# A change to a kernel

A Trainium2 kernel in Tile for eight cores. Each change is traced through the code before it is run; then its result is given, and at the end why.

## The inputs

From the reference program:

~~~python
kernel_name = 'mk_seq_preln_d1_jaxref_r4_d5dede'
_drawn_inputs = setup_float32
def setup_float32(seed: int=0):
    np.random.seed(seed)
    _w = jnp.asarray
    def _L0_attn_setup():
        import math
        import jax, jax.numpy as jnp
        import numpy as np
        D_MODEL = 256
        N_HEADS = 16
        HEAD_DIM = D_MODEL // N_HEADS
        B, L = (1, 1024)
        def _slopes(n_heads):
            ratio = 2.0 ** (-8.0 / n_heads)
            return jnp.asarray([ratio ** (i + 1) for i in range(n_heads)], dtype=jnp.float32)
        key = jax.random.key(0)
        ks = jax.random.split(key, 5)
        scale = 1.0 / math.sqrt(D_MODEL)
        return {'x': jax.random.normal(ks[0], (B, L, D_MODEL), dtype=jnp.float32), 'q_w': jax.random.normal(ks[1], (D_MODEL, D_MODEL), dtype=jnp.float32) * scale, 'k_w': jax.random.normal(ks[2], (D_MODEL, D_MODEL), dtype=jnp.float32) * scale, 'v_w': jax.random.normal(ks[3], (D_MODEL, D_MODEL), dtype=jnp.float32) * scale, 'o_w': jax.random.normal(ks[4], (D_MODEL, D_MODEL), dtype=jnp.float32) * scale}
    _L0_attn_in = _L0_attn_setup()
    def _L0_ffn_setup():
        import jax, jax.numpy as jnp
        import numpy as np
        B, S, D, F, E = (8, 256, 256, 1024, 8)
        EPS = 1e-05
        key = jax.random.key(0)
        ks = jax.random.split(key, 4)
        s = 0.02
        return {'input_features': jax.random.normal(ks[0], (B, S, D), jnp.float32), 'centroids': jax.random.normal(ks[1], (E, D), jnp.float32) * 0.1, 'ln_g': jnp.ones((E, D), jnp.float32), 'ln_b': jnp.zeros((E, D), jnp.float32), 'w1': jax.random.normal(ks[2], (E, D, F), jnp.float32) * s, 'b1': jnp.zeros((E, F), jnp.float32), 'w2': jax.random.normal(ks[3], (E, F, D), jnp.float32) * s, 'b2': jnp.zeros((E, D), jnp.float32)}
    _L0_ffn_in = _L0_ffn_setup()
    _d = {'L0_attn_x': _L0_attn_in['x'], 'L0_attn_q_w': _L0_attn_in['q_w'], 'L0_attn_k_w': _L0_attn_in['k_w'], 'L0_attn_v_w': _L0_attn_in['v_w'], 'L0_attn_o_w': _L0_attn_in['o_w'], 'L0_ffn_centroids': _L0_ffn_in['centroids'], 'L0_ffn_ln_g': _L0_ffn_in['ln_g'], 'L0_ffn_ln_b': _L0_ffn_in['ln_b'], 'L0_ffn_w1': _L0_ffn_in['w1'], 'L0_ffn_b1': _L0_ffn_in['b1'], 'L0_ffn_w2': _L0_ffn_in['w2'], 'L0_ffn_b2': _L0_ffn_in['b2']}
    _x0 = _d['L0_attn_x']
    _d['L0_attn_x'] = jax.random.normal(jax.random.fold_in(jax.random.key(0), 1), (4, 1024, 256), dtype=_x0.dtype)
    del _x0
    return _d
def setup_float32(seed=0):
    import zlib
    import numpy as np
    out = dict(_drawn_inputs(seed))
    spreads = {'L0_ffn_ln_g': (1.0, 0.6),
     'L0_ffn_ln_b': (0.0, 0.8),
     'L0_ffn_b1': (0.0, 0.41),
     'L0_ffn_b2': (0.0, 0.1)}
    factors = {}
    for name, (base, spread) in spreads.items():
        noise = np.random.default_rng([zlib.crc32(name.encode()), seed]).standard_normal(out[name].shape)
        drawn = base * np.exp(spread * noise) if base else spread * noise
        out[name] = jnp.asarray(drawn.astype(out[name].dtype))
    for name, factor in factors.items():
        out[name] = (out[name] * factor).astype(out[name].dtype)
    return out
def setup_inputs():
    return {k: jnp.asarray(v).astype(jnp.bfloat16) for k, v in setup_float32(0).items()}
~~~

## The kernel

This version passes the check below. Lines that stand in the diff are not repeated here, as marked.

~~~python
import numpy as np
import ml_dtypes
import concourse.bass as bass
import concourse.tile as tile
from concourse import mybir
BF = mybir.dt.bfloat16
F32 = mybir.dt.float32
I16 = mybir.dt.int16
U32 = mybir.dt.uint32
A = mybir.ActivationFunctionType
OP = mybir.AluOpType
AX = mybir.AxisListType
EPS = 1e-5
SEGS = ((0, 2), (2, 4))
NH = 16
CAP = 64
def input_shard_spec():
    return {"L0_attn_x": (("core_a", "core_b"), None, None)}
def _bf(a):
    return np.asarray(a, dtype=np.float32).astype(ml_dtypes.bfloat16)
def _const_tables():
    ident = np.eye(128, dtype=np.float32)
    upper = np.triu(np.ones((128, 128), np.float32), 1)
    ones = np.ones((128, 128), np.float32)
    base = np.tile(np.arange(8, dtype=np.float32) * (CAP / 128.0), (128, 2))
    kaux = np.zeros((128, 1024), np.float32)
    k = np.arange(1024)
    for i in range(4):
        kaux[32 * i + 16] = (k // 128) * 128
        kaux[32 * i + 17] = (k // 128) * 128
        kaux[32 * i + 18] = k % 128
        kaux[32 * i + 19] = k % 128
        kaux[32 * i + 20] = 1.0
    ratio = 2.0 ** (-8.0 / NH)
    j = np.arange(512)
    qaux = np.zeros((128, 4, 512), np.float32)
    for h in range(NH):
        s = np.float32(4.0 * ratio ** (h + 1))
        hi = np.float32(_bf(s))
        lo = np.float32(_bf(s - hi))
        r = 32 * (h % 4)
        qaux[r + 16, h // 4] = hi
        qaux[r + 17, h // 4] = lo
        qaux[r + 18, h // 4] = hi
        qaux[r + 19, h // 4] = lo
        qaux[r + 20, h // 4] = -s * (2 * j + 64)
    main = np.concatenate([ident, upper, ones, base], axis=1)
    aux = np.concatenate([kaux, qaux.reshape(128, 2048)], axis=1)
    kl = np.arange(128)[:, None]
    jj = np.arange(64)[None, :]
    mask = np.stack([(kl <= 2 * jj + c).astype(np.float32) for c in range(2)])
    iota = np.tile(np.arange(8 * CAP, dtype=np.int16), (128, 1))
    return _bf(main), _bf(aux), _bf(mask), iota
def kernel(tc, ins, outs):
    nc = tc.nc
    V, S, T, G = nc.vector, nc.scalar, nc.tensor, nc.gpsimd
    x = ins["L0_attn_x"]
    out = outs[0]
    main_np, aux_np, mask_np, iota_np = _const_tables()
    main_d = nc.inline_tensor(main_np, name="c_main")
    aux_d = nc.inline_tensor(aux_np, name="c_aux")
    mask_d = nc.inline_tensor(mask_np, name="c_mask")
    iota_d = nc.inline_tensor(iota_np, name="c_iota")
    S.preload_act_table_set("natural_log_exp_and_others")
    par_t = T.snap(T.partition_id() % 2)
    par_s = nc.sync.snap(nc.sync.partition_id() % 2)
    with (
        tc.tile_pool(name="cst", bufs=1) as cp,
# ... lines 69 to 77 stand in the diff
        nc.scalar.dma_start(xt[:, 2:4], xr[:, 2:4])
        wqn = cp.tile([128, 2, 256], BF, name="wqn")
        wkn = cp.tile([128, 2, 256], BF, name="wkn")
        wv = cp.tile([128, 2, 256], BF, name="wv")
        cm = cp.tile([128, main_np.shape[1]], BF, name="cm")
        nc.sync.dma_start(cm[:], main_d[:, :])
        nc.scalar.dma_start(wkn[:], ins["L0_attn_k_w"].rearrange("(a p) n -> p a n", p=128))
        nc.sync.dma_start(wqn[:], ins["L0_attn_q_w"].rearrange("(a p) n -> p a n", p=128))
        nc.scalar.dma_start(wv[:], ins["L0_attn_v_w"].rearrange("(a p) n -> p a n", p=128))
        nc.sync.dma_start(xt[:, 4:8], xr[:, 4:8])
        ca = cp.tile([128, 3072], BF, name="ca")
        nc.sync.dma_start(ca[:], aux_d[:, :])
        mask = cp.tile([128, 64], BF, name="mask")
        nc.sync.dma_start(mask[:], mask_d[bass.ds(par_s, 1)].rearrange("c p j -> p (c j)"))
        xo = cp.tile([128, 4, 256], BF, name="xo")
        nc.sync.dma_start(xo[:], x[0].rearrange("(n p c) d -> p n c d", p=128, c=2)[:, :, bass.ds(par_s, 1), :].rearrange("p n c d -> p n (c d)"))
        ow = cp.tile([128, 2, 256], BF, name="ow")
        nc.sync.dma_start(ow[:], ins["L0_attn_o_w"].rearrange("(a p) n -> p a n", p=128))
        cent = cp.tile([8, 256], BF, name="cent")
        nc.sync.dma_start(cent[:], ins["L0_ffn_centroids"][:, :])
        gb = cp.tile([8, 2, 256], BF, name="gb")
        nc.sync.dma_start(gb[:, 0], ins["L0_ffn_ln_g"][:, :])
        nc.sync.dma_start(gb[:, 1], ins["L0_ffn_ln_b"][:, :])
        b1n = cp.tile([64, 128], BF, name="b1n")
        nc.sync.dma_start(b1n[:], ins["L0_ffn_b1"].rearrange("e (a p) -> (e a) p", p=128))
        iota = cp.tile([128, 8 * CAP], I16, name="iota")
        nc.sync.dma_start(iota[:], iota_d[:, :])
        b2r = cp.tile([128, 4, 256], BF, name="b2r")
        for hf in range(2):
            src = ins["L0_ffn_b2"].rearrange("(s h) d -> h s d", h=2)[hf : hf + 1]
            nc.sync.dma_start(b2r[64 * hf : 64 * hf + 64], src.broadcast_to([64, 4, 256]))
        w1 = cp.tile([128, 8, 2, 1024], BF, name="w1")
        w2 = cp.tile([128, 8, 8, 256], BF, name="w2")
        for e in range(0, 8, 2):
            nc.sync.dma_start(w1[:, e : e + 2], ins["L0_ffn_w1"][e : e + 2].rearrange("e (a p) f -> p e a f", p=128))
            nc.sync.dma_start(w2[:, e : e + 2], ins["L0_ffn_w2"][e : e + 2].rearrange("e (a p) d -> p e a d", p=128))
        ident = cm[:, 0:128]
        upper = cm[:, 128:256]
        ones = cm[:, 256:384]
        base2 = cm[:, 384:400]
        kaux = ca[:, 0:1024]
        qaux = ca[:, 1024:3072].rearrange("p (g j) -> p g j", g=4)
        eps = cp.tile([128, 1], F32, name="eps")
        G.memset(eps[:], EPS)
        eps2 = cp.tile([128, 1], F32, name="eps2")
        G.memset(eps2[:], EPS * EPS)
        zer = cp.tile([128, 272], BF, name="zer")
        G.memset(zer[:], 0.0)
        wq = cp.tile([128, 2, 16, 32], BF, name="wq")
        wk = cp.tile([128, 2, 16, 32], BF, name="wk")
        G.memset(wk[:], 0.0)
# ... lines 129 to 135 stand in the diff
            G.memset(pd[:, :, 0:64], 0.0)
            pds.append(pd)
        S.copy(wk[:, :, :, 0:16], wkn[:].rearrange("p a (h r) -> p a h r", r=16))
        S.copy(wq[:, :, :, 0:16], wqn[:].rearrange("p a (h r) -> p a h r", r=16))
        xn = cp.tile([128, 8, 256], BF, name="xn")
# ... lines 141 to 147 stand in the diff
                st = wp.tile([128, 6], F32, name="st")
                V.bn_stats(st[:], xt[:, 4 * hf + n])
# ... lines 150 to 302 stand in the diff
                T.matmul(x1[:, 256:264], lhsT=xoT[:, a, js], rhs=cT[:, 1, a], start=False, stop=False, skip_group_check=True)
# ... lines 304 to 395 stand in the diff
            with tc.collective(replica_groups=[list(range(8))], shared_outs=[ev[:]], sems=1) as ccx:
                (recv,) = ccx.sems
                ccx.remote_dma_broadcast_einops(ev[:], ob[:].rearrange("p c d -> p (c d)"), remote_sem=recv, repeat="R p f -> S p R f")
# ... lines 399 to 411 stand in the diff
~~~

## The check

Each version is built for the chip and then run in the instruction-level simulator with its race detector on. The run must end, and the outputs must be finite and agree with the reference within bounds. A version can fail by a data race, a semaphore race, a deadlock, NaN or inf, wrong values, a read of memory that it has not written, or a refusal by the build. The simulator fills memory that was never written with NaN and refuses most reads of bytes that still belong to an earlier tile. Tile gives a tile its slot at its first write; tiles of one tag take their slots in the order in which the code first writes them, while other ready work may be reordered; a deadlock over slots is found when the kernel is built.

## Change 1, to the kernel above

~~~diff
--- before.py
+++ after.py
@@ -69,9 +69,10 @@
         tc.tile_pool(name="wk", bufs=2) as wp,
         tc.tile_pool(name="ps", bufs=2, space=bass.MemoryType.PSUM) as pp,
     ):
-        def pm(dt=F32):
-            t = pp.tile([128, 512], F32, name="m", tag="m")
-            return t
+        def pm():
+            return pp.tile([128, 512], F32, name="m", tag="m", bufs=1)
+        def pb():
+            return pp.tile([128, 2, 512], F32, name="s", tag="s", bufs=3)
         xt = cp.tile([128, 8, 256], BF, name="xt")
         xr = x[0].rearrange("(n p) d -> p n d", p=128)
         nc.sync.dma_start(xt[:, 0:2], xr[:, 0:2])
@@ -129,7 +130,7 @@
         G.memset(wq[:], 0.0)
         va = cp.tile([128, 8, 16, 17], BF, name="va")
         G.memset(va[:], 1.0)
-        NPD = 4
+        NPD = 8
         pds = []
         for i in range(NPD):
             pd = cp.tile([128, 2, 512], BF, name=f"pd{i}")
@@ -141,7 +142,7 @@
         xnT = cp.tile([128, 2, 1024], BF, name="xnT")
         KT = cp.tile([128, 4, 1024], BF, name="KT")
         QT = cp.tile([128, 4, 512], BF, name="QT")
-        for hf in range(2):
+        def ln(hf):
             mv = wp.tile([128, 4, 2], F32, name="mv")
             rs = wp.tile([128, 4], F32, name="rs")
             for n in range(4):
@@ -150,153 +151,201 @@
                 V.bn_aggr(mv[:, n], st[:])
             S.activation(rs[:], mv[:, :, 1], A.Ln, bias=eps[:])
             S.activation(rs[:], rs[:], A.Exp, scale=-0.5)
-            ptr = pm()
-            pt = ptr[:].bitcast(BF).rearrange("p (a n t) -> p a n t", a=2, n=4)
             for n in range(4):
                 V.tensor_scalar(xn[:, 4 * hf + n], xt[:, 4 * hf + n], mv[:, n, 0:1], rs[:, n : n + 1], OP.subtract, OP.mult)
+        def tr_mm(hf, pt):
+            for n in range(4):
                 for d in range(2):
                     T.transpose(pt[:, d, n], xn[:, 4 * hf + n, 128 * d : 128 * d + 128], ident)
+        def k_mm(hf, g, dst):
             hs = slice(512 * hf, 512 * hf + 512)
+            for d in range(2):
+                T.matmul(dst, lhsT=wk[:, d, 4 * g : 4 * g + 4].rearrange("p h r -> p (h r)"), rhs=xnT[:, d, hs], start=d == 0, stop=d == 1)
+        def q_mm(hf, g2, dst):
+            hs = slice(512 * hf, 512 * hf + 512)
+            for gg in range(2):
+                g = 2 * g2 + gg
+                for d in range(2):
+                    rhs = xnT[:, d, hs].rearrange("p (j c) -> p c j", c=2)[:, bass.ds(par_t, 1), :].rearrange("p c j -> p (c j)")
+                    T.matmul(dst[:, 256 * gg : 256 * gg + 256], lhsT=wq[:, d, 4 * g : 4 * g + 4].rearrange("p h r -> p (h r)"), rhs=rhs, start=d == 0, stop=d == 1)
+        def v_mm(hf, n2, dst):
+            n0 = 4 * hf + 2 * n2
+            for nn in range(2):
+                for d in range(2):
+                    T.matmul(dst[:, 256 * nn : 256 * nn + 256], lhsT=xnT[:, d, 128 * (n0 + nn) : 128 * (n0 + nn) + 128], rhs=wv[:, d], start=d == 0, stop=d == 1)
+        def qkv_head(hf):
+            hs = slice(512 * hf, 512 * hf + 512)
+            js = slice(256 * hf, 256 * hf + 256)
+            pt = pm()[:].bitcast(BF).rearrange("p (a n t) -> p a n t", a=2, n=4)
+            tr_mm(hf, pt)
             V.tensor_copy(xnT[:, 0, hs].rearrange("p (n t) -> p n t", n=4), pt[:, 0])
             S.copy(xnT[:, 1, hs].rearrange("p (n t) -> p n t", n=4), pt[:, 1])
+            for g2 in range(2):
+                pk = pb()
+                for gg in range(2):
+                    k_mm(hf, 2 * g2 + gg, pk[:, gg])
+                V.tensor_tensor(KT[:, 2 * g2 : 2 * g2 + 2, hs], pk[:], kaux[:, hs].unsqueeze(1).broadcast_to([128, 2, 512]), OP.add)
+            pq = pb()
+            for g2 in range(2):
+                q_mm(hf, g2, pq[:, g2])
+            V.tensor_tensor(QT[:, :, js], pq[:].rearrange("p b (g j) -> p (b g) j", g=2), qaux[:, :, js], OP.add)
+            pv = pb()
+            for n2 in range(2):
+                v_mm(hf, n2, pv[:, n2])
+            for n2 in range(2):
+                S.copy(va[:, 4 * hf + 2 * n2 : 4 * hf + 2 * n2 + 2, :, 0:16], pv[:, n2].rearrange("p (n h r) -> p n h r", n=2, h=16))
+        def qkv_gen(hf):
+            hs = slice(512 * hf, 512 * hf + 512)
+            js = slice(256 * hf, 256 * hf + 256)
+            pt = pm()[:].bitcast(BF).rearrange("p (a n t) -> p a n t", a=2, n=4)
+            tr_mm(hf, pt)
+            V.tensor_copy(xnT[:, :, hs].rearrange("p a (n t) -> p a n t", n=4), pt[:])
+            yield 600
             for g in range(4):
                 pk = pm()
-                for d in range(2):
-                    T.matmul(pk[:], lhsT=wk[:, d, 4 * g : 4 * g + 4].rearrange("p h r -> p (h r)"), rhs=xnT[:, d, hs], start=d == 0, stop=d == 1)
+                k_mm(hf, g, pk[:])
                 V.tensor_tensor(KT[:, g, hs], pk[:], kaux[:, hs], OP.add)
-            js = slice(256 * hf, 256 * hf + 256)
+                yield 530
             for g2 in range(2):
                 pq = pm()
-                for gg in range(2):
-                    g = 2 * g2 + gg
-                    for d in range(2):
-                        rhs = xnT[:, d, hs].rearrange("p (j c) -> p c j", c=2)[:, bass.ds(par_t, 1), :].rearrange("p c j -> p (c j)")
-                        T.matmul(pq[:, 256 * gg : 256 * gg + 256], lhsT=wq[:, d, 4 * g : 4 * g + 4].rearrange("p h r -> p (h r)"), rhs=rhs, start=d == 0, stop=d == 1)
+                q_mm(hf, g2, pq[:])
                 V.tensor_tensor(QT[:, 2 * g2 : 2 * g2 + 2, js], pq[:].rearrange("p (g j) -> p g j", g=2), qaux[:, 2 * g2 : 2 * g2 + 2, js], OP.add)
+                yield 530
             for n2 in range(2):
                 pv = pm()
-                n0 = 4 * hf + 2 * n2
-                for nn in range(2):
-                    for d in range(2):
-                        T.matmul(pv[:, 256 * nn : 256 * nn + 256], lhsT=xnT[:, d, 128 * (n0 + nn) : 128 * (n0 + nn) + 128], rhs=wv[:, d], start=d == 0, stop=d == 1)
-                S.copy(va[:, n0 : n0 + 2, :, 0:16], pv[:].rearrange("p (n h r) -> p n h r", n=2, h=16))
+                v_mm(hf, n2, pv[:])
+                V.tensor_copy(va[:, 4 * hf + 2 * n2 : 4 * hf + 2 * n2 + 2, :, 0:16], pv[:].rearrange("p (n h r) -> p n h r", n=2, h=16))
+                yield 530
         xoT = cp.tile([128, 2, 512], BF, name="xoT")
-        ptr = pm()
-        pt = ptr[:].bitcast(BF).rearrange("p (a n t) -> p a n t", a=2, n=4)
-        for n in range(4):
-            for d in range(2):
-                T.transpose(pt[:, d, n], xo[:, n, 128 * d : 128 * d + 128], ident)
-        V.tensor_copy(xoT[:].rearrange("p a (n t) -> p a n t", n=4), pt[:])
-        cmean = cp.tile([8, 1], F32, name="cmean")
-        V.reduce_sum(cmean[:], cent[:], axis=AX.X)
-        V.tensor_scalar_mul(cmean[:], cmean[:], 1.0 / 256.0)
-        cc = cp.tile([8, 256], F32, name="cc")
-        V.tensor_scalar(cc[:], cent[:], cmean[:], None, OP.subtract)
-        chl = cp.tile([8, 2, 256], BF, name="chl")
-        V.tensor_copy(chl[:, 0], cc[:])
-        V.tensor_tensor(chl[:, 1], cc[:], chl[:, 0], OP.subtract)
-        ptr = pm()
-        pt = ptr[:].bitcast(BF)
-        for i in range(2):
-            for d in range(2):
-                T.transpose(pt[:, 16 * i + 8 * d : 16 * i + 8 * d + 8], chl[:, i, 128 * d : 128 * d + 128], ident[0:8, 0:8])
-                T.transpose(pt[:, 32 + 16 * i + 8 * d : 32 + 16 * i + 8 * d + 8], gb[:, i, 128 * d : 128 * d + 128], ident[0:8, 0:8])
-        T.transpose(pt[:, 64:128], b1n[:], ident[0:64, 0:64])
         cT = cp.tile([128, 2, 2, 8], BF, name="cT")
-        V.tensor_copy(cT[:].rearrange("p i d e -> p (i d e)"), pt[:, 0:32])
         gbT = cp.tile([128, 2, 2, 8], F32, name="gbT")
-        V.tensor_copy(gbT[:].rearrange("p i d e -> p (i d e)"), pt[:, 32:64])
         b1T = cp.tile([128, 8, 8], F32, name="b1T")
-        V.tensor_copy(b1T[:].rearrange("p e a -> p (e a)"), pt[:, 64:128])
-        ptr = pm()
-        pt = ptr[:].bitcast(BF).rearrange("p (a n t) -> p a n t", a=2, n=4)
-        for a in range(2):
-            for d in range(2):
-                T.transpose(pt[:, a, d], ow[:, a, 128 * d : 128 * d + 128], ident)
-        owT = cp.tile([128, 2, 2, 128], BF, name="owT")
-        V.tensor_copy(owT[:], pt[:, :, 0:2])
-        poc = pm()
-        for a in range(2):
-            for q, (d, i) in enumerate(((0, 0), (0, 1), (1, 0), (1, 1))):
-                T.matmul(poc[:, 8 * a : 8 * a + 8], lhsT=owT[:, a, d], rhs=cT[:, i, d], start=q == 0, stop=q == 3)
         rO = cp.tile([128, 2, 264], BF, name="rO")
         rX = cp.tile([128, 2, 264], BF, name="rX")
         ocl = cp.tile([128, 2, 8], BF, name="ocl")
-        G.memset(rX[:], 0.0)
-        for a in range(2):
-            V.tensor_copy(rO[:, a, 0:256], ow[:, a])
-            V.tensor_copy(rO[:, a, 256:264], poc[:, 8 * a : 8 * a + 8])
-            V.tensor_tensor(ocl[:, a], poc[:, 8 * a : 8 * a + 8], rO[:, a, 256:264], OP.subtract)
-            G.tensor_copy(rX[:, a, 128 * a : 128 * a + 128], ident)
-            G.tensor_copy(rX[:, a, 256:264], cT[:, 0, a])
-        every = []
+        def pre_gen():
+            cmean = cp.tile([8, 1], F32, name="cmean")
+            V.reduce_sum(cmean[:], cent[:], axis=AX.X)
+            V.tensor_scalar_mul(cmean[:], cmean[:], 1.0 / 256.0)
+            cc = cp.tile([8, 256], F32, name="cc")
+            V.tensor_scalar(cc[:], cent[:], cmean[:], None, OP.subtract)
+            chl = cp.tile([8, 2, 256], BF, name="chl")
+            V.tensor_copy(chl[:, 0], cc[:])
+            V.tensor_tensor(chl[:, 1], cc[:], chl[:, 0], OP.subtract)
+            yield 0
+            pt = pm()[:].bitcast(BF)
+            for i in range(2):
+                for d in range(2):
+                    T.transpose(pt[:, 16 * i + 8 * d : 16 * i + 8 * d + 8], chl[:, i, 128 * d : 128 * d + 128], ident[0:8, 0:8])
+                    T.transpose(pt[:, 32 + 16 * i + 8 * d : 32 + 16 * i + 8 * d + 8], gb[:, i, 128 * d : 128 * d + 128], ident[0:8, 0:8])
+            T.transpose(pt[:, 64:128], b1n[:], ident[0:64, 0:64])
+            V.tensor_copy(cT[:].rearrange("p i d e -> p (i d e)"), pt[:, 0:32])
+            V.tensor_copy(gbT[:].rearrange("p i d e -> p (i d e)"), pt[:, 32:64])
+            V.tensor_copy(b1T[:].rearrange("p e a -> p (e a)"), pt[:, 64:128])
+            yield 400
+            pt = pm()[:].bitcast(BF).rearrange("p (a n t) -> p a n t", a=2, n=4)
+            for a in range(2):
+                for d in range(2):
+                    T.transpose(pt[:, a, d], ow[:, a, 128 * d : 128 * d + 128], ident)
+            owT = cp.tile([128, 2, 2, 128], BF, name="owT")
+            V.tensor_copy(owT[:], pt[:, :, 0:2])
+            yield 300
+            poc = pm()
+            for a in range(2):
+                for q, (d, i) in enumerate(((0, 0), (0, 1), (1, 0), (1, 1))):
+                    T.matmul(poc[:, 8 * a : 8 * a + 8], lhsT=owT[:, a, d], rhs=cT[:, i, d], start=q == 0, stop=q == 3)
+            V.tensor_copy(rO[:, :, 256:264], poc[:, 0:16].rearrange("p (a e) -> p a e", a=2))
+            V.tensor_tensor(ocl[:], poc[:, 0:16].rearrange("p (a e) -> p a e", a=2), rO[:, :, 256:264], OP.subtract)
+            V.tensor_copy(rO[:, :, 0:256], ow[:])
+            V.tensor_copy(rX[:, :, 256:264], cT[:, 0])
+            yield 300
+            pt = pm()[:].bitcast(BF).rearrange("p (a n t) -> p a n t", a=2, n=4)
+            for n in range(4):
+                for d in range(2):
+                    T.transpose(pt[:, d, n], xo[:, n, 128 * d : 128 * d + 128], ident)
+            V.tensor_copy(xoT[:].rearrange("p a (n t) -> p a n t", n=4), pt[:])
+            yield 600
+        accs = {}
+        ons = {}
+        x1s = {}
+        def waves(qc):
+            blocks = list(range(2 * qc))
+            out_ = []
+            for g in range(4):
+                out_.append((qc, g, True, blocks[:2]))
+                rest = blocks[2:]
+                for i in range(0, len(rest), 4):
+                    out_.append((qc, g, False, rest[i : i + 4]))
+            return out_
         state = dict(u=0)
-        def attention(qc):
-            acc = pp.tile([128, 512], F32, name="acc", tag="acc")
-            T.matmul(acc[:, 0:272], lhsT=zer[:, 0:128], rhs=zer[:], start=True, stop=False, skip_group_check=True)
-            av = acc[:, 0:272].rearrange("p (h r) -> p h r", r=17)
+        def s_wave(w):
+            qc, g, diag, blks = w
             j0 = 128 * qc
-            nfull = 2 * qc
-            units = []
-            blocks = list(range(nfull))
-            units.append((True, blocks[:2]))
-            rest = blocks[2:]
-            for i in range(0, len(rest), 4):
-                units.append((False, rest[i : i + 4]))
-            for pair in range(8):
-                g = pair // 2
-                i0 = 2 * (pair % 2)
-                for diag, blks in units:
-                    ps = pp.tile([128, 2, 512], F32, name="s", tag="s")
-                    pieces = []
-                    col = 0
-                    if diag:
-                        pieces.append((2 * qc + 1, j0 + 64, 64, 0))
-                        pieces.append((2 * qc, j0, 128, 64))
-                        col = 192
-                    for kb in blks:
-                        pieces.append((kb, j0, 128, col))
-                        col += 128
-                    for kb, jq, n, c0 in pieces:
-                        for hh in range(2):
-                            rows = slice(32 * (i0 + hh), 32 * (i0 + hh) + 32)
-                            T.matmul(ps[:, hh, c0 : c0 + n], lhsT=KT[rows, g, 128 * kb : 128 * kb + 128], rhs=QT[rows, g, jq : jq + n], start=True, stop=True)
-                    if diag:
-                        pt_ = pds[state["u"] % NPD]
-                        state["u"] += 1
-                        off = 64
-                    else:
-                        pt_ = wp.tile([128, 2, 512], BF, name="pf", bufs=4)
-                        off = 0
-                    S.activation(pt_[:, :, off : off + col], ps[:, :, 0:col], A.Exp, scale=0.25)
-                    if diag:
-                        G.tensor_tensor(
-                            pt_[:, :, 64:192].rearrange("p h (r j) -> p h r j", r=2),
-                            pt_[:, :, 64:192].rearrange("p h (r j) -> p h r j", r=2),
-                            mask[:].unsqueeze(1).unsqueeze(1).broadcast_to([128, 2, 2, 64]),
-                            OP.mult,
-                        )
-                    for hh in range(2):
-                        h = 4 * g + i0 + hh
-                        todo = [(kb, c0 + off) for kb, jq, n, c0 in pieces]
-                        if diag:
-                            todo[0] = (todo[0][0], 0)
-                        for kb, c0 in reversed(todo):
-                            T.matmul(av[:, h], lhsT=pt_[:, hh, c0 : c0 + 128], rhs=va[:, kb, h], start=False, stop=False, skip_group_check=True)
-            return av
-        def project(qc, av):
+            pieces = []
+            col = 0
+            if diag:
+                pieces = [(2 * qc + 1, j0 + 64, 64, 0), (2 * qc, j0, 128, 64)]
+                col = 192
+            for kb in blks:
+                pieces.append((kb, j0, 128, col))
+                col += 128
+            ps = [pb(), pb()]
+            for kb, jq, n, c0 in pieces:
+                for i in range(4):
+                    rows = slice(32 * i, 32 * i + 32)
+                    T.matmul(ps[i // 2][:, i % 2, c0 : c0 + n], lhsT=KT[rows, g, 128 * kb : 128 * kb + 128], rhs=QT[rows, g, jq : jq + n], start=True, stop=True)
+            return dict(w=w, ps=ps, pieces=pieces, col=col)
+        def exp_wave(r):
+            qc, g, diag, blks = r["w"]
+            r["P"] = []
+            for i in range(2):
+                if diag:
+                    pt_ = pds[state["u"] % NPD]
+                    state["u"] += 1
+                    off = 64
+                else:
+                    pt_ = wp.tile([128, 2, 512], BF, name="pf", bufs=6)
+                    off = 0
+                S.activation(pt_[:, :, off : off + r["col"]], r["ps"][i][:, :, 0 : r["col"]], A.Exp, scale=0.25)
+                if diag:
+                    mk = pt_[:, :, 64:192].rearrange("p h (r j) -> p h r j", r=2)
+                    eng = V if (qc == 0 and i == 1) else G
+                    eng.tensor_tensor(mk, mk, mask[:].unsqueeze(1).unsqueeze(1).broadcast_to([128, 2, 2, 64]), OP.mult)
+                r["P"].append(pt_)
+            r["off"] = off
+        def pv_wave(r):
+            qc, g, diag, blks = r["w"]
+            if qc not in accs:
+                acc = pp.tile([128, 512], F32, name="acc", tag="acc", bufs=1)
+                T.matmul(acc[:, 0:272], lhsT=zer[:, 0:128], rhs=zer[:], start=True, stop=False, skip_group_check=True)
+                accs[qc] = acc[:, 0:272].rearrange("p (h r) -> p h r", r=17)
+            av = accs[qc]
+            for i in range(4):
+                h = 4 * g + i
+                todo = [(kb, c0 + r["off"]) for kb, jq, n, c0 in r["pieces"]]
+                if diag:
+                    todo[0] = (todo[0][0], 0)
+                for kb, c0 in reversed(todo):
+                    T.matmul(av[:, h], lhsT=r["P"][i // 2][:, i % 2, c0 : c0 + 128], rhs=va[:, kb, h], start=False, stop=False, skip_group_check=True)
+        def normalize(qc):
+            av = accs[qc]
             rec = wp.tile([128, 16], F32, name="rec")
             V.reciprocal(rec[:], av[:, :, 16])
             on = wp.tile([128, 16, 16], BF, name="on")
             V.tensor_tensor(on[:], av[:, :, 0:16], rec[:].unsqueeze(2).broadcast_to([128, 16, 16]), OP.mult)
-            ptr = pm()
-            pt = ptr[:].bitcast(BF)[:, 0:256].rearrange("p (a t) -> p a t", a=2)
-            onf = on[:].rearrange("p h r -> p (h r)")
+            ons[qc] = on
+        def project_gen(qc, tail):
+            pt = pm()[:].bitcast(BF)[:, 0:256].rearrange("p (a t) -> p a t", a=2)
+            onf = ons[qc][:].rearrange("p h r -> p (h r)")
             for a in range(2):
                 T.transpose(pt[:, a], onf[:, 128 * a : 128 * a + 128], ident)
             oT = wp.tile([128, 2, 128], BF, name="oT")
-            V.tensor_copy(oT[:], pt[:])
-            x1 = pp.tile([128, 512], F32, name="acc", tag="acc")
+            if tail:
+                S.copy(oT[:], pt[:])
+            else:
+                V.tensor_copy(oT[:], pt[:])
+            yield 150
+            x1 = pb()[:, 0] if tail else pm()
             js = slice(128 * qc, 128 * qc + 128)
             for a in range(2):
                 T.matmul(x1[:, 0:264], lhsT=xoT[:, a, js], rhs=rX[:, a], start=a == 0, stop=False, skip_group_check=True)
@@ -304,92 +353,134 @@
             for a in range(2):
                 T.matmul(x1[:, 0:264], lhsT=oT[:, a], rhs=rO[:, a], start=False, stop=False, skip_group_check=True)
                 T.matmul(x1[:, 256:264], lhsT=oT[:, a], rhs=ocl[:, a], start=False, stop=a == 1, skip_group_check=True)
-            return x1
-        def moe(qcs, x1s):
-            nq = len(qcs)
-            mx = wp.tile([128, nq, 8], F32, name="mx")
-            ix = wp.tile([128, nq, 8], U32, name="ix")
-            oh = wp.tile([128, nq, 8], BF, name="oh")
-            mv = wp.tile([128, nq, 2], F32, name="mv2")
-            for c in range(nq):
-                V.max_with_indices(mx[:, c], ix[:, c], x1s[c][:, 256:264])
-                V.tensor_scalar(oh[:, c], iota[:, 0:8], ix[:, c, 0:1], None, OP.is_equal)
-                st = wp.tile([128, 6], F32, name="st2")
-                V.bn_stats(st[:], x1s[c][:, 0:256])
-                V.bn_aggr(mv[:, c], st[:])
-            pr = pm()
+            x1b = wp.tile([128, 264], F32, name="x1b", bufs=4)
+            V.tensor_copy(x1b[:], x1[:, 0:264])
+            x1s[qc] = x1b
+            yield 650
+        mxs = {}
+        def route1(qc, k):
+            if k not in mxs:
+                mx = wp.tile([128, 2, 8], F32, name="mx")
+                ix = wp.tile([128, 2, 8], U32, name="ix")
+                oh = wp.tile([128, 2, 8], BF, name="oh")
+                mv = wp.tile([128, 2, 2], F32, name="mv2")
+                mxs[k] = (mx, ix, oh, mv)
+            mx, ix, oh, mv = mxs[k]
+            c = qc % 2
+            V.max_with_indices(mx[:, c], ix[:, c], x1s[qc][:, 256:264])
+            V.tensor_scalar(oh[:, c], iota[:, 0:8], ix[:, c, 0:1], None, OP.is_equal)
+            st = wp.tile([128, 6], F32, name="st2")
+            V.bn_stats(st[:], x1s[qc][:, 0:256])
+            V.bn_aggr(mv[:, c], st[:])
+        obs = {}
+        def moe_gen(k, tail):
+            nq = 2
+            mx, ix, oh, mv = mxs[k]
+            xs = [x1s[2 * k], x1s[2 * k + 1]]
+            def bank():
+                return pb()[:, 0] if tail else pm()[:]
+            pr = bank()
             T.matmul(pr[:, 0 : 8 * nq], lhsT=ones, rhs=base2[:, 0 : 8 * nq], start=True, stop=False, skip_group_check=True)
             for c in range(nq):
                 T.matmul(pr[:, 8 * c : 8 * c + 8], lhsT=upper, rhs=oh[:, c], start=False, stop=False, skip_group_check=True)
                 for c2 in range(c):
                     T.matmul(pr[:, 8 * c : 8 * c + 8], lhsT=ones, rhs=oh[:, c2], start=False, stop=False, skip_group_check=True)
+            rr = wp.tile([128, 2, nq], F32, name="rr")
+            S.activation(rr[:, 0], mv[:, :, 1], A.Ln, bias=eps[:])
+            S.activation(rr[:, 1], mv[:, :, 1], A.Ln, bias=eps2[:], scale=1.0 + EPS)
+            S.activation(rr[:], rr[:], A.Exp, scale=-0.5)
             sl = wp.tile([128, nq, 8], F32, name="sl")
             V.tensor_tensor(sl[:], pr[:, 0 : 8 * nq].rearrange("p (c e) -> p c e", c=nq), oh[:], OP.mult)
             slot = wp.tile([128, nq], F32, name="slot")
             V.reduce_sum(slot[:], sl[:], axis=AX.X)
+            yield 200
             perm = wp.tile([128, nq, 8 * CAP], BF, name="perm")
             for c in range(nq):
                 V.tensor_scalar(perm[:, c], iota[:], slot[:, c : c + 1], None, OP.is_equal)
-            rr = wp.tile([128, 2, nq], F32, name="rr")
-            S.activation(rr[:, 0], mv[:, :, 1], A.Ln, bias=eps[:])
-            S.activation(rr[:, 1], mv[:, :, 1], A.Ln, bias=eps2[:], scale=1.0 + EPS)
-            S.activation(rr[:], rr[:], A.Exp, scale=-0.5)
             xn2 = wp.tile([128, nq, 256], BF, name="xn2")
             for c in range(nq):
-                V.tensor_scalar(xn2[:, c], x1s[c][:, 0:256], mv[:, c, 0:1], rr[:, 1, c : c + 1], OP.subtract, OP.mult)
+                V.tensor_scalar(xn2[:, c], xs[c][:, 0:256], mv[:, c, 0:1], rr[:, 1, c : c + 1], OP.subtract, OP.mult)
+            yield 0
+            ns = 8 * CAP // 128
             xg = wp.tile([128, 2, 8, CAP], BF, name="xg")
             for d in range(2):
-                pg = pm()
+                pg = bank()
                 for c in range(nq):
                     T.matmul(pg[:], lhsT=xn2[:, c, 128 * d : 128 * d + 128], rhs=perm[:, c], start=c == 0, stop=c == nq - 1)
                 for e in range(8):
-                    V.tensor_scalar(xg[:, d, e], pg[:, CAP * e : CAP * e + CAP], gbT[:, 0, d, e : e + 1], gbT[:, 1, d, e : e + 1], OP.mult, OP.add)
-            mr = wp.tile([128, nq], F32, name="mr")
-            V.tensor_tensor(mr[:], mv[:, :, 0], rr[:, 0], OP.mult)
-            r1p = wp.tile([128, nq], F32, name="r1p")
-            V.tensor_scalar_add(r1p[:], rr[:, 0], 1.0)
+                    if tail and d == 1:
+                        S.activation(xg[:, d, e], pg[:, CAP * e : CAP * e + CAP], A.Identity, bias=gbT[:, 1, d, e : e + 1], scale=gbT[:, 0, d, e : e + 1])
+                    else:
+                        V.tensor_scalar(xg[:, d, e], pg[:, CAP * e : CAP * e + CAP], gbT[:, 0, d, e : e + 1], gbT[:, 1, d, e : e + 1], OP.mult, OP.add)
+                yield 560
+            pT = wp.tile([128, ns, nq, 128], BF, name="pT")
             bs = wp.tile([128, nq, 256], F32, name="bs")
-            for c in range(nq):
-                V.tensor_scalar(bs[:, c], x1s[c][:, 0:256], r1p[:, c : c + 1], mr[:, c : c + 1], OP.mult, OP.subtract)
             al = wp.tile([128, nq], F32, name="al")
-            V.tensor_tensor(al[:], mx[:, :, 0], rr[:, 0], OP.mult)
-            S.activation(al[:], al[:], A.Exp, scale=-1.0)
-            V.tensor_scalar(al[:], al[:], 1e30, 1.0, OP.min, OP.add)
-            V.reciprocal(al[:], al[:])
-            ns = 8 * CAP // 128
-            pT = wp.tile([128, ns, nq, 128], BF, name="pT")
-            ptr = pm()
-            pt = ptr[:].bitcast(BF).rearrange("p (s c t) -> p s c t", s=ns, c=1024 // 128 // ns)
-            for s in range(ns):
+            ysb = wp.tile([128, ns, 256], BF, name="ysb")
+            hsb = {}
+            def misc():
+                pt = bank().bitcast(BF).rearrange("p (s c t) -> p s c t", s=ns, c=1024 // 128 // ns)
+                for s in range(ns):
+                    for c in range(nq):
+                        T.transpose(pt[:, s, c], perm[:, c, 128 * s : 128 * s + 128], ident)
+                if tail:
+                    S.copy(pT[:], pt[:, :, 0:nq])
+                else:
+                    V.tensor_copy(pT[:], pt[:, :, 0:nq])
+            def misc2():
+                mr = wp.tile([128, nq], F32, name="mr")
+                V.tensor_tensor(mr[:], mv[:, :, 0], rr[:, 0], OP.mult)
+                r1p = wp.tile([128, nq], F32, name="r1p")
+                V.tensor_scalar_add(r1p[:], rr[:, 0], 1.0)
                 for c in range(nq):
-                    T.transpose(pt[:, s, c], perm[:, c, 128 * s : 128 * s + 128], ident)
-            V.tensor_copy(pT[:], pt[:, :, 0:nq])
-            ysb = wp.tile([128, ns, 256], BF, name="ysb")
-            for s in range(ns):
-                hsb = []
-                for e in (2 * s, 2 * s + 1):
-                    ph = pm()
-                    phv = ph[:].rearrange("p (a t) -> p a t", a=8)
-                    for a in range(8):
-                        for d in range(2):
-                            T.matmul(phv[:, a], lhsT=w1[:, e, d, 128 * a : 128 * a + 128], rhs=xg[:, d, e], start=d == 0, stop=d == 1)
-                    hb = wp.tile([128, 8, CAP], BF, name="hb")
-                    V.tensor_tensor(hb[:], phv[:], b1T[:, e].unsqueeze(2).broadcast_to([128, 8, CAP]), OP.add)
-                    hr = wp.tile([128, 8, CAP], BF, name="hr", bufs=4)
-                    V.tensor_scalar_max(hr[:], hb[:], 0.0)
-                    hsb.append(hr)
-                py = pm()
+                    V.tensor_scalar(bs[:, c], xs[c][:, 0:256], r1p[:, c : c + 1], mr[:, c : c + 1], OP.mult, OP.subtract)
+                V.tensor_tensor(al[:], mx[:, :, 0], rr[:, 0], OP.mult)
+                S.activation(al[:], al[:], A.Exp, scale=-1.0)
+                V.tensor_scalar(al[:], al[:], 1e30, 1.0, OP.min, OP.add)
+                V.reciprocal(al[:], al[:])
+            def s1(e):
+                phv = bank().rearrange("p (a t) -> p a t", a=8)
+                for a in range(8):
+                    for d in range(2):
+                        T.matmul(phv[:, a], lhsT=w1[:, e, d, 128 * a : 128 * a + 128], rhs=xg[:, d, e], start=d == 0, stop=d == 1)
+                hb = wp.tile([128, 8, CAP], BF, name="hb")
+                V.tensor_tensor(hb[:], phv[:], b1T[:, e].unsqueeze(2).broadcast_to([128, 8, CAP]), OP.add)
+                hr = wp.tile([128, 8, CAP], BF, name="hr", bufs=5)
+                if tail:
+                    S.activation(hr[:], hb[:], A.Relu)
+                else:
+                    G.tensor_scalar(hr[:], hb[:], 3e38, 0.0, OP.min, OP.max)
+                hsb[e] = hr
+            def s2(s):
+                py = bank()
                 for a in range(8):
                     for i in range(2):
-                        T.matmul(py[64 * i : 64 * i + 64, 0:256], lhsT=hsb[i][:, a], rhs=w2[:, 2 * s + i, a], start=a == 0, stop=a == 7)
+                        T.matmul(py[64 * i : 64 * i + 64, 0:256], lhsT=hsb[2 * s + i][:, a], rhs=w2[:, 2 * s + i, a], start=a == 0, stop=a == 7)
                 V.tensor_tensor(ysb[:, s], py[:, 0:256], b2r[:, s], OP.add)
+            s1(0)
+            yield 530
+            s1(1)
+            yield 530
+            misc()
+            yield 500
+            for s in range(ns):
+                if s + 1 < ns:
+                    s1(2 * s + 2)
+                    yield 530
+                    s1(2 * s + 3)
+                    yield 530
+                if s == 0:
+                    misc2()
+                s2(s)
+                yield 1100
             ob = wp.tile([128, nq, 256], BF, name="ob")
             for c in range(nq):
-                pf = pm()
+                pf = bank()
                 for s in range(ns):
                     T.matmul(pf[:, 0:256], lhsT=pT[:, s, c], rhs=ysb[:, s], start=s == 0, stop=s == ns - 1)
                 V.scalar_tensor_tensor(ob[:, c], pf[:, 0:256], al[:, c : c + 1], bs[:, c], OP.mult, OP.add)
-            return ob
+                yield 550
+            obs[k] = ob
         def send(qcs, ob):
             nq = len(qcs)
             ev = cp.tile([128, 8, nq * 256], BF, name=f"ev{qcs[0]}")
@@ -399,13 +490,83 @@
                 ccx.wait_inc(recv, 16, acquire=[ev[:]])
             dst = out.rearrange("b (n p c) d -> b c p n d", p=128, c=2)
             for r in range(8):
-                eng = (nc.sync, nc.scalar)[r % 2]
-                eng.dma_start(dst[r // 2, r % 2, :, qcs[0] : qcs[0] + nq], ev[:, r].rearrange("p (n d) -> p n d", n=nq))
-        for q0, q1 in SEGS:
-            qcs = list(range(q0, q1))
-            x1s = []
-            for qc in qcs:
-                av = attention(qc)
-                x1s.append(project(qc, av))
-            ob = moe(qcs, x1s)
-            send(qcs, ob)
+                nc.sync.dma_start(dst[r // 2, r % 2, :, qcs[0] : qcs[0] + nq], ev[:, r].rearrange("p (n d) -> p n d", n=nq))
+        queue = []
+        def step():
+            while queue:
+                try:
+                    return next(queue[0])
+                except StopIteration:
+                    queue.pop(0)
+            return None
+        def drain():
+            while step() is not None:
+                pass
+        def seg_a():
+            for qc in range(2):
+                yield from project_gen(qc, False)
+                route1(qc, 0)
+                yield 0
+            yield from moe_gen(0, False)
+        def seg_b2():
+            yield from project_gen(2, False)
+            route1(2, 1)
+            yield 0
+        ET = mybir.EngineType
+        with tc.manual_schedule(engines={ET.PE, ET.Activation, ET.DVE, ET.Pool}):
+            ln(0)
+            qkv_head(0)
+            ln(1)
+            queue.append(qkv_gen(1))
+            allw = [w for qc in range(4) for w in waves(qc)]
+            nw = len(allw)
+            cost = lambda w: 2 * (60 + 1.67 * ((192 if w[2] else 0) + 128 * len(w[3])))
+            recs = {0: s_wave(allw[0])}
+            credit = 0.0
+            LAG = 2
+            def fill(n):
+                nonlocal credit
+                while n > 0 and credit > 0:
+                    c = step()
+                    if c is None:
+                        credit = 0.0
+                        return
+                    credit -= max(c, 100)
+                    n -= 1
+            def do_pv(t):
+                pv_wave(recs[t])
+                qc = allw[t][0]
+                if t + 1 == nw or allw[t + 1][0] != qc:
+                    normalize(qc)
+                    if qc == 0:
+                        queue.append(pre_gen())
+                    if qc == 1:
+                        queue.append(seg_a())
+                    if qc == 2:
+                        queue.append(seg_b2())
+            for t in range(nw):
+                exp_wave(recs[t])
+                w = allw[t]
+                credit = min(credit, 0) + cost(w) - 216 - 0.5 * (192 + 128 * len(w[3])) - 25 * 4 * (len(w[3]) + 2 * w[2])
+                if t + 1 < nw:
+                    if allw[t + 1][0] == 2 and w[0] == 1:
+                        drain_q = [q for q in queue]
+                        while queue and queue[0] is drain_q[0] and len(queue) >= len(drain_q):
+                            if step() is None:
+                                break
+                    recs[t + 1] = s_wave(allw[t + 1])
+                fill(1)
+                if t >= LAG:
+                    do_pv(t - LAG)
+                fill(2)
+            for t in range(nw - LAG, nw):
+                do_pv(t)
+            drain()
+        send([0, 1], obs[0])
+        with tc.manual_schedule(engines={ET.PE, ET.Activation, ET.DVE, ET.Pool}):
+            queue.append(project_gen(3, True))
+            drain()
+            route1(3, 1)
+            queue.append(moe_gen(1, True))
+            drain()
+        send([2, 3], obs[1])
~~~

### Trace

1. The diff, hunk by hunk.
 - Pools: `pm()` becomes tag "m" with bufs=1 (one bank). New `pb()` is tag "s", two banks, bufs=3.
 - `NPD` goes from 4 to 8, so `pds` grows by four 2048-byte tiles.
 - `for hf` becomes `ln(hf)`. Q, K and V move into `qkv_head` and `qkv_gen`.
 - Preparation of `xoT`, `cT`, `gbT`, `b1T`, `rO`, `rX` and `ocl` moves into `pre_gen`, and several lines change there.
 - Attention is split into `s_wave`, `exp_wave`, `pv_wave` and `normalize`. "acc" has bufs=1 and "pf" bufs=6.
 - `project_gen` copies x1 to the SBUF tile `x1b`. `route1` and `moe_gen` replace `moe`, with `hr` bufs=5.
 - `send` uses only `nc.sync` for the output DMAs.
 - A work queue drives the generators inside `tc.manual_schedule`.

2. PSUM space. "m" takes 1 bank, "s" takes 3 × 2 = 6, and "acc" takes 1. The total is 8, and the Trainium skill's PSUM page gives 8 banks per partition. The sum fits exactly.

3. SBUF space per partition, in bytes.
 - Constants: xt 4096, three weights 3072, cm 800, ca 6144, mask 128, xo 2048, ow 1024, cent 512, gb 1024, b1n 256, iota 1024, b2r 2048, w1 and w2 65536, eps, eps2 and zer 608, wq and wk 4096, va 4352, pds 16384, xn and xnT 8192, KT 8192, QT 4096. That is 133632.
 - Then xoT 2048, cT, gbT and b1T 448, cmean, cc and chl 2080, owT 1024, rO and rX 2112, ocl 32, two ev 16384. The running total is 157760.
 - Work tiles: pf 12288, x1b 4224, perm 4096, xn2 2048, xg 4096, pT 4096, bs 4096, ysb 4096, hb 2048, hr 5120, ob 2048, on and oT 2048, about 1216 of small tiles. That is 51520.
 - The total is 209280 against about 208 KiB = 212992. It fits with some 3.6 KiB left.

4. Do the score slots deadlock? `s_wave` takes `ps = [pb(), pb()]`, so wave 0 takes slots 0 and 1. Wave 1 takes slot 2, then slot 0, which is freed by the first `S.activation` of wave 0. `exp_wave(recs[t])` is written before `s_wave(allw[t + 1])`, so that activation precedes the need. Later waves rotate the same way.

5. Do the probability tiles hold? At `exp_wave(t)` the PV matmuls are written through t-3, because `do_pv(t - LAG)` follows with LAG = 2. Waves t-2, t-1 and t are live, which is 6 tiles of two heads each. `pf` has 6 and `pds` has 8. The columns 0:64 of each pd come from `G.memset(pd[:, :, 0:64], 0.0)`, which still runs for all NPD tiles. The first diagonal piece reads 0:128, covered by that memset and by the exp from column 64.

6. Does the second half of K exist before qc = 2 reads it? Running the credit:
 - qc 0 waves add 2·(60+1.67·192) − 216 − 96 − 200 ≈ 249. Waves with 448 columns add 776.
 - t=0: 249, one step of 600, leaving −351. t=2: 147, then 530. t=4: two steps. t=5: one. t=6: two.
 - Seven of the nine `qkv_gen` yields are then out. At t=7, `allw[8][0] == 2 and w[0] == 1` runs the rest before `s_wave(allw[8])`.
 - `pre_gen` was appended at `do_pv(3)`, t=5, and runs at t=7 and t=8.

7. Can `on` (bufs=2) or `acc` close a cycle? `normalize(2)` at t=17 needs the slot of `on` for qc 0, whose reader is the transpose in `project_gen(0)`. `seg_a` is queued at t=9. At t=10 the credit is about 703, so both `project_gen(0)` steps are issued there. Project 1 follows at about t=11. Both transposes are in the PE stream before `normalize(2)`, so nothing waits on a later PE instruction. "acc" for the next qc is first written after `normalize` of the previous one. No cycle.

8. "m" with one slot: each `pm()` tile gets its last reader before the generator writes the next (for example `V.tensor_copy(oT[:], pt[:])` comes before `x1 = pm()`). Only `queue[0]` advances. In the tail, `bank()` draws on "s" instead. `hr` holds e = 0 to 3 at `s2(0)`, under 5.

9. New operands. `G.tensor_scalar(hr[:], hb[:], 3e38, 0.0, OP.min, OP.max)` is all SBUF, and PSUM is what GpSimd cannot reach. The mask multiply on G also stays in SBUF. `S.activation(..., A.Identity, bias=gbT, scale=gbT)` uses [128,1] pointers, which the ScalarE page allows.

10. Moved preparation: who writes each byte of `rO`, `ocl` and `rX`?
 - `rO`: `V.tensor_copy(rO[:, :, 256:264], ...)` and `V.tensor_copy(rO[:, :, 0:256], ow[:])`. All 264 columns are covered.
 - `ocl`: fully written by the subtract.
 - `rX`: the old code had `G.memset(rX[:], 0.0)`, `G.tensor_copy(rX[:, a, 128 * a : 128 * a + 128], ident)` and the 256:264 copy. The first two are removed. The new code has only `V.tensor_copy(rX[:, :, 256:264], cT[:, 0])`.

11. Is there another writer of `rX[:, :, 0:256]`? `rX = cp.tile([128, 2, 264], BF, name="rX")` is created inside the hunk that rewrites lines 150 to 302. In the added lines and the unchanged printed lines after it, the name occurs only in that one copy and in `T.matmul(x1[:, 0:264], lhsT=xoT[:, a, js], rhs=rX[:, a], start=a == 0, ...)`. Every elided region stands in the diff, so no hidden line can write it. `cp` gives each name its own bytes with bufs=1, so columns 0 to 255 hold no earlier tile's data.

12. What the read gives. At about t=10, `project_gen(0)` multiplies `xoT` by `rX[:, 0]`, whose first 256 columns were never written and hold NaN. Each of the 256 output columns of x1 sums 128 products with NaN, so x1[:, 0:256] is NaN in every row. The later `rO` matmuls only add. `V.tensor_copy(x1b[:], x1[:, 0:264])` carries it on; `bn_stats`, `xn2` and `bs` inherit it, and `bs` goes into `ob`.

13. `send`: all eight output DMAs on sync read `ev` after `wait_inc(recv, 16, acquire=[ev[:]])`, which is unchanged. Nothing earlier than step 12 breaks.

14. Weighing. Space, slots, queue order and operands close. One fault is certain on every schedule: the residual identity in `rX` is no longer laid down, while the matmul still reads all 264 columns. It is a partly unwritten tile rather than another tile's bytes, so it should show as NaN in x1 and from there in the output. Reporting as an unwritten read is the nearest alternative.

Verdict before the run: it produces NaN or inf (chance of passing: 3 in 100).

### Result

The version read memory that it had not written, or went out of bounds.

~~~text
concourse.bass_interp.WorkerFailure: Worker process crashed during simulation: 1 (exit code 1), 2 (exit code 1), 3 (exit code 1), 4 (exit code 1), 5 (exit code 1), 6 (exit code 1), 7 (exit code 1), 8 (exit code 1)
Worker 1 raised RuntimeError: Attempt to read data for sbuf tensor rX_189 (id: 45) accessed memory that's partially uninitialized
(The other workers' errors are in this exception's `raised`, and on stderr.)
~~~

## Trying a fix

Steps 10 to 12 found this fault: the message's `rX_189` is the tile `rX`, whose columns 0:256 lost both writers. The check refused the partly unwritten read before any NaN reached the output. The repair restores the zeros and identity blocks before `project_gen` reads them.

~~~diff
--- before.py
+++ after.py
@@ -223,4 +223,7 @@
         rO = cp.tile([128, 2, 264], BF, name="rO")
         rX = cp.tile([128, 2, 264], BF, name="rX")
+        G.memset(rX[:], 0.0)
+        for a in range(2):
+            G.tensor_copy(rX[:, a, 128 * a : 128 * a + 128], ident)
         ocl = cp.tile([128, 2, 8], BF, name="ocl")
         def pre_gen():
~~~

The memset writes all 264 columns of both halves, and the two copies lay down the residual identity; `pre_gen` still fills 256:264 afterwards. All three Pool instructions stand before the manual schedule and need only `cm`, so they close no cycle. No space is added. The remaining risk is a second fault past the first projection, in `moe_gen`, the tail or `send`, which the stopped run never reached. The slot and coverage counts there hold, so a pass is likely. Chance of passing: 87 in 100.

The patched version passed the check.

The pass confirms that the restored zero fill and identity close the refused read and that the outputs agree with the reference, in the simulator; the patched version was not run on a chip. It cures the fault, because the residual gets its operand back. It gives up part of the change: setup work on Pool that the change had removed. The same writes could stand in `pre_gen`, before its copy of `cT` into `rX`, since a memset after that copy would erase it.

## Why change 1 failed

The deciding rule is that a matmul's read of a tile is refused when part of what it reads was never written; it comes from the check's statement and the message. Before the change, the memset and the identity copies filled every column of `rX` that the residual matmul reads. A memset alone would only end the refusal of the read and leave wrong values, since the residual `xo` passes through the identity. A chip would be harmed too (not run): the code shows leftover bytes multiplied in where the residual belongs.

The trace in hindsight. Steps 10 and 11 decided it and hold. Step 14's "should show as NaN in x1" and the verdict of NaN or inf are false, and step 12's NaN chain never runs: the read of `rX` itself is refused, so no x1 value follows. Step 7's "credit is about 703" is false: t=8 ends near -503, t=9 adds 335 and t=10 adds 776, giving about 608. Both `project_gen(0)` steps still fit, 150 then 650. Step 4's "slots 0 and 1" is a guess: `qkv_head` writes four `pb()` tiles first. Its order of exp before the next scores holds. The patched version's pass, with the same pools and queue, closes the space and slot doubts for the simulator.

To carry over. When code that fills a tile is moved or rewritten, list each old write of that tile by column range and check that the new writes still cover, with the same values, every column that a later instruction reads.
